# A change to a kernel

A Trainium2 kernel in Tile for eight cores. Each change is traced through the code before it is run; then its result is given, and at the end why.

## The inputs

From the reference program:

~~~python
kernel_name = 'mk_decoder_postln_d1_seqx_r8_4dee4f'
~~~

The reference program's inputs, by name, type and shape, before any split over the cores:

~~~text
x: bfloat16 [16, 56, 128]
ctx_768: bfloat16 [16, 1500, 96]
L0_attn_in_proj_w: bfloat16 [128, 288]
L0_attn_conv_w: bfloat16 [4, 1, 288]
L0_attn_conv_b: bfloat16 [288]
L0_attn_theta: bfloat16 [1, 1, 32, 4, 4]
L0_attn_decay_slopes: bfloat16 [28]
L0_attn_anchor_slopes: bfloat16 [4]
L0_attn_score_scale: bfloat16 [32]
L0_attn_deriv_logits: bfloat16 [3]
L0_attn_norm_scale: bfloat16 [32]
L0_attn_W_re: bfloat16 [16, 4]
L0_attn_W_im: bfloat16 [16, 4]
L0_attn_out_proj_w: bfloat16 [128, 128]
L0_xattn_Wq: bfloat16 [128, 128]
L0_xattn_bq: bfloat16 [128]
L0_xattn_Wk: bfloat16 [96, 128]
L0_xattn_bk: bfloat16 [128]
L0_xattn_Wv: bfloat16 [96, 128]
L0_xattn_bv: bfloat16 [128]
L0_ffn_Wr: bfloat16 [8, 128]
L0_ffn_br: bfloat16 [8]
L0_ffn_W1: bfloat16 [8, 512, 128]
L0_ffn_b1: bfloat16 [8, 512]
L0_ffn_W2: bfloat16 [8, 128, 512]
L0_ffn_b2: bfloat16 [8, 128]
L0_ffn_gamma: bfloat16 [128]
L0_ffn_beta: bfloat16 [128]
~~~

## The kernel

This version passes the check below.

~~~python
import math
import concourse.bass as bass
import concourse.tile as tile
from concourse import mybir
ACT = mybir.ActivationFunctionType
OP = mybir.AluOpType
AX = mybir.AxisListType
F32 = mybir.dt.float32
F16 = mybir.dt.float16
BF = mybir.dt.bfloat16
E = mybir.EngineType
U32 = mybir.dt.uint32
I32 = mybir.dt.int32
SHARD = ("core_a", "core_b", "hbm")
MAGIC = 12582912.0
TWO_PI = 6.283185
T = 128
def input_shard_spec():
    return {
        "x": (SHARD, None, None),
        "ctx_768": (SHARD, None, None),
        "L0_ffn_W1": (SHARD, None, None),
        "L0_ffn_b1": (SHARD, None),
        "L0_ffn_W2": (SHARD, None, None),
    }
def bcast(ap, parts):
    return ap.unsqueeze(0).broadcast_to([parts] + list(ap.shape))
def kernel(tc: tile.TileContext, ins: dict, outs: list) -> None:
    nc = tc.nc
    V, S, G, PE, SY = nc.vector, nc.scalar, nc.gpsimd, nc.tensor, nc.sync
    ins = {k: v[tuple(slice(None) for _ in v.shape)] for k, v in ins.items()}
    A = {k[8:]: v for k, v in ins.items() if k.startswith("L0_attn_")}
    X = {k[9:]: v for k, v in ins.items() if k.startswith("L0_xattn_")}
    Fn = {k[7:]: v for k, v in ins.items() if k.startswith("L0_ffn_")}
    x_in, ctx_in, out = ins["x"], ins["ctx_768"], outs[0][:, :, :]
    groups = [list(range(8))]
    with (
        tc.tile_pool(name="sb", bufs=1) as sb,
        tc.tile_pool(name="ps", bufs=1, space=bass.MemoryType.PSUM) as ps,
        tc.manual_schedule(engines={E.PE, E.Activation, E.DVE, E.SP}),
    ):
        def st(shape, dt, name):
            return sb.tile(shape, dt, name=name)
        psum = ps.tile([128, 8, 512], F32, name="psum")
        def pt(bank, shape, dt=F32):
            v = psum[0:shape[0], bank]
            v = v.bitcast(BF) if dt == BF else v
            v = v[:, 0:math.prod(shape[1:])]
            if len(shape) == 3:
                v = v.rearrange("p (a b) -> p a b", a=shape[1])
            if len(shape) == 4:
                v = v.rearrange("p (a b c) -> p a b c", a=shape[1], b=shape[2])
            return v
        x_bf = st([56, 2, 128], BF, "x_bf")
        SY.dma_start(out=x_bf[:], in_=x_in.rearrange("b l d -> l b d"))
        cw = st([4, 288], BF, "cw")
        S.dma_start(out=cw[:], in_=A["conv_w"].rearrange("j o c -> j (o c)"))
        S.preload_act_table_set("natural_log_exp_and_others")
        w_in = st([128, 288], BF, "w_in")
        SY.dma_start(out=w_in[:], in_=A["in_proj_w"])
        sl = st([T, 32], BF, "sl")
        SY.dma_start(out=sl[:, 0:28], in_=bcast(A["decay_slopes"], T))
        SY.dma_start(out=sl[:, 28:32], in_=bcast(A["anchor_slopes"], T))
        ssc = st([T, 32], BF, "ssc")
        SY.dma_start(out=ssc[:], in_=bcast(A["score_scale"], T))
        dl = st([T, 3], BF, "dl")
        SY.dma_start(out=dl[:], in_=bcast(A["deriv_logits"], T))
        th = st([T, 512], BF, "th")
        SY.dma_start(out=th[:], in_=bcast(A["theta"].flatten(), T))
        wq = st([128, 128], BF, "wq")
        SY.dma_start(out=wq[:], in_=X["Wq"])
        wk = st([96, 128], BF, "wk")
        SY.dma_start(out=wk[:], in_=X["Wk"])
        wo = st([128, 128], BF, "wo")
        SY.dma_start(out=wo[:], in_=A["out_proj_w"])
        w1 = st([128, 4, 128], BF, "w1")
        SY.dma_start(out=w1[:], in_=Fn["W1"].rearrange("e (p c) d -> p (e c) d", c=4))
        b1 = st([128, 4], BF, "b1")
        SY.dma_start(out=b1[:], in_=Fn["b1"].rearrange("e (p c) -> p (e c)", c=4))
        ctr = st([125, 2, 12, 96], BF, "ctr")
        SY.dma_start(out=ctr[:].rearrange("p b c d -> p b (c d)"), in_=ctx_in.rearrange("b (p c) d -> p b (c d)", c=12))
        w2 = st([128, 512], BF, "w2")
        SY.dma_start(out=w2[:], in_=Fn["W2"].rearrange("e d f -> d (e f)"))
        bq = st([128, 1], BF, "bq")
        SY.dma_start(out=bq[:], in_=X["bq"].unsqueeze(1))
        wv = st([96, 128], BF, "wv")
        SY.dma_start(out=wv[:], in_=X["Wv"])
        bvb = st([T, 128], BF, "bvb")
        SY.dma_start(out=bvb[:], in_=bcast(X["bv"], T))
        wr = st([8, 128], BF, "wr")
        SY.dma_start(out=wr[:], in_=Fn["Wr"])
        br = st([T, 8], BF, "br")
        SY.dma_start(out=br[:], in_=bcast(Fn["br"], T))
        b2 = st([8, 128], BF, "b2")
        SY.dma_start(out=b2[:], in_=Fn["b2"])
        gam = st([T, 128], BF, "gam")
        SY.dma_start(out=gam[:], in_=bcast(Fn["gamma"], T))
        bet = st([T, 128], BF, "bet")
        SY.dma_start(out=bet[:], in_=bcast(Fn["beta"], T))
        pool_order = tc.manual_schedule(engines={E.Pool})
        pool_order.__enter__()
        wz = st([128, 128], BF, "wz")
        V.memset(wz[:], 0.0)
        p_warm = pt(7, [128, 128])
        def warm(n):
            for _ in range(n):
                PE.matmul(p_warm[:], wz[:], wz[:], start=True, stop=True)
        idb = st([128, 128], BF, "idb")
        V.memset(idb[:], 1.0)
        G.affine_select(out=idb[:], in_=idb[:], pattern=[[1, 128]], compare_op=OP.is_equal,
                        fill=0.0, base=0, channel_multiplier=-1)
        par = st([T, 1], I32, "par")
        G.iota(par[:], pattern=[[0, 1]], base=0, channel_multiplier=1)
        cb = st([1, 288], BF, "cb")
        G.dma_start(out=cb[:], in_=A["conv_b"].unsqueeze(0))
        wri = st([4, 2, 16], BF, "wri")
        for r, k in enumerate(("W_re", "W_im")):
            G.dma_start(out=wri[:, r], in_=A[k].rearrange("(h m) o -> h (m o)", h=4))
        nsb = st([4, 2, 4], BF, "nsb")
        G.dma_start(out=nsb[:], in_=A["norm_scale"].rearrange("(r h m) -> h r m", r=2, h=4))
        xT = st([128, 128], BF, "xT")
        V.memset(xT[:], 0.0)
        zx, zg, zs = st([128, 131], BF, "zx"), st([128, 131], BF, "zg"), st([32, 131], BF, "zs")
        for z in (zx, zg, zs):
            V.memset(z[:, 0:3], 0.0)
        ones = st([1, 128], BF, "ones")
        V.memset(ones[:], 1.0)
        epst = st([128, 1], F32, "epst")
        V.memset(epst[:], 1e-5)
        hpi = st([T, 1], F32, "hpi")
        V.memset(hpi[:], math.pi / 2)
        lnb = st([128, 1], F32, "lnb")
        V.memset(lnb[:], -10.0 * math.log(2.0))
        r2c = st([T, 128], BF, "r2c")
        tri = st([T, T], BF, "tri")
        V.memset(tri[:], 1.0)
        blk = st([128, 32, 4], BF, "blk")
        V.memset(blk[:], 1.0)
        pos0 = st([T, 1], I32, "pos0")
        V.tensor_scalar(pos0[:], par[:], 63, None, OP.bitwise_and)
        npos = st([T, 32], F32, "npos")
        V.tensor_scalar(npos[:, 0:28], pos0[:].broadcast_to([T, 28]), 55.0, -55.0, OP.min, OP.add)
        V.tensor_scalar(npos[:, 28:32], pos0[:].broadcast_to([T, 4]), 55.0, -1.0, OP.min, OP.mult)
        sel = st([4, 32, 4], BF, "sel")
        V.tensor_scalar(sel[:], idb[0:4, 0:4].unsqueeze(1).broadcast_to([4, 32, 4]), -1.0, None, OP.mult)
        cen = st([128, 128], BF, "cen")
        V.tensor_scalar(cen[:], idb[:], -1.0 / 128, None, OP.add)
        idf = st([128, 128], F32, "idf")
        V.tensor_copy(idf[:], idb[:])
        G.affine_select(out=tri[:], in_=tri[:], pattern=[[1, T]], compare_op=OP.is_ge,
                        fill=0.0, base=0, channel_multiplier=-1)
        G.memset(tri[0:64, 64:128], 0.0)
        cwT = st([128, 3, 4], F32, "cwT")
        dg = st([128, 4, 128], BF, "dg")
        wns4 = st([4, 8, 4], BF, "wns4")
        def pool_mid():
            G.tensor_tensor(dg[:], idb[:].unsqueeze(1).broadcast_to([128, 4, 128]), cwT[:, 1].unsqueeze(2).broadcast_to([128, 4, 128]), OP.mult)
            G.affine_select(out=blk[:], in_=blk[:], pattern=[[-4, 32], [0, 4]], compare_op=OP.is_ge,
                            fill=0.0, base=0, channel_multiplier=1)
            G.affine_select(out=blk[:], in_=blk[:], pattern=[[4, 32], [0, 4]], compare_op=OP.is_ge,
                            fill=0.0, base=3, channel_multiplier=-1)
            G.tensor_tensor(wns4[:], wri[:].rearrange("p r (m o) -> p (r m) o", o=4),
                            nsb[:].rearrange("p r m -> p (r m)").unsqueeze(2).broadcast_to([4, 8, 4]), OP.mult)
        p_wn = pt(4, [128, 32], F32)
        wns = st([128, 8, 4], BF, "wns")
        bd = st([128, 8, 32, 4], BF, "bd")
        wn_mm = lambda: PE.matmul(p_wn[:], sel[:].rearrange("p k h -> p (k h)"), wns4[:].rearrange("p r o -> p (r o)"), start=True, stop=True)
        wn_cp = lambda: V.tensor_copy(wns[:].rearrange("p r o -> p (r o)"), p_wn[:])
        def pool_bd(r):
            G.tensor_tensor(bd[:, 4 * r:4 * r + 4], blk[:].unsqueeze(1).broadcast_to([128, 4, 32, 4]),
                            wns[:, 4 * r:4 * r + 4].unsqueeze(2).broadcast_to([128, 4, 32, 4]), OP.mult)
        w1m = st([128, 4, 128], BF, "w1m")
        def make_w1m():
            G.tensor_tensor(w1m[:, :, 0:127], w1[:, :, 0:127], w1[:, :, 127:128].broadcast_to([128, 4, 127]), OP.subtract)
            G.tensor_copy(w1m[:, :, 127], b1[:])
        bqx = st([128, 128], BF, "bqx")
        iot = st([T, 8], F32, "iot")
        warm(6)
        p_xT = pt(0, [128, 2, 64], BF)
        for b in range(2):
            PE.transpose(p_xT[:, b, 0:56], x_bf[:, b], idb[0:56, 0:56])
        p_cw = pt(3, [128, 3, 4], BF)
        for n in (2, 0, 1):
            c = min(128, 288 - 128 * n)
            PE.transpose(p_cw[0:c, n], cw[:, 128 * n:128 * n + c], idb[0:4, 0:4])
        V.tensor_copy(xT[:].rearrange("d (b l) -> d b l", b=2)[:, :, 0:56], p_xT[:, :, 0:56])
        V.tensor_copy(cwT[0:32, 2], p_cw[0:32, 2])
        V.tensor_copy(cwT[:, 0:2], p_cw[:, 0:2])
        ds = st([32, 4, 32], BF, "ds")
        V.tensor_tensor(ds[:], idb[0:32, 0:32].unsqueeze(1).broadcast_to([32, 4, 32]), cwT[0:32, 2].unsqueeze(2).broadcast_to([32, 4, 32]), OP.mult)
        dx = st([128, 4, 128], BF, "dx")
        for j in range(4):
            V.tensor_scalar(dx[:, j], idb[:], cwT[:, 0, j:j + 1], None, OP.mult)
        pool_mid()
        xTv = xT[:]
        p_zs, p_zx, p_zg = pt(4, [32, T]), pt(0, [128, T]), pt(6, [128, T])
        PE.matmul(p_zs[:], w_in[:, 256:288], xTv, start=True, stop=True)
        PE.matmul(p_zx[:], w_in[:, 0:128], xTv, start=True, stop=True)
        PE.matmul(p_zg[:], w_in[:, 128:256], xTv, start=True, stop=True)
        S.copy(zs[:, 3:131], p_zs[:])
        S.copy(zx[:, 3:131], p_zx[:])
        na = st([T, 32], F32, "na")
        S.activation(na[:], sl[:], ACT.Abs)
        sp = st([T, 32], F32, "sp")
        V.scalar_tensor_tensor(sp[:], sl[:], 0.0, npos[:], OP.max, OP.mult)
        p_sr = pt(5, [T, 32], F32)
        p_x = pt(1, [T, 128], F32)
        p_g = pt(2, [128, T], F32)
        for j in range(4):
            PE.matmul(p_sr[:], zs[:, j:j + T], ds[:, j], start=j == 0, stop=False)
        PE.matmul(p_sr[:], ones[:], cb[:, 256:288], start=False, stop=True)
        PE.matmul(p_x[:], ones[:], cb[:, 0:128], start=True, stop=False)
        for j in range(4):
            PE.matmul(p_x[:], zx[:, j:j + T], dx[:, j], start=False, stop=j == 3)
        xv = p_x[:]
        warm(6)
        spe = st([T, 32], F32, "spe")
        S.activation(spe[:], na[:], ACT.Exp, scale=-1.0)
        spl = st([T, 32], F32, "spl")
        S.activation(spl[:], spe[:], ACT.Ln, bias=1.0)
        S.copy(zg[:, 3:131], p_zg[:])
        s1 = st([T, 32], F32, "s1")
        V.tensor_tensor(s1[:], p_sr[:], ssc[:], OP.mult)
        s2 = st([T, 32], F32, "s2")
        V.tensor_scalar(s2[:], s1[:], 20.0, -20.0, OP.min, OP.max)
        dmx = st([T, 1], F32, "dmx")
        V.tensor_reduce(dmx[:], dl[:], AX.X, OP.max, negate=True)
        dec = st([T, 32], F32, "dec")
        V.tensor_tensor(dec[:], spl[:], npos[:], OP.mult)
        s3 = st([T, 32], F32, "s3")
        V.tensor_tensor(s3[:], s2[:], sp[:], OP.add)
        arg = st([T, 32], F32, "arg")
        V.tensor_tensor(arg[:], dec[:], s3[:], OP.add)
        de = st([T, 3], F32, "de")
        dsum = st([T, 1], F32, "dsum")
        S.activation(de[:], dl[:], ACT.Exp, bias=dmx[:], accum_out=dsum[:])
        pwx = st([T, 32, 4], BF, "pwx")
        S.activation(pwx[:], arg[:].unsqueeze(2).broadcast_to([T, 32, 4]), ACT.Exp)
        S.preload_act_table_set("silu_and_others")
        ph = st([T, 4, 128], F32, "ph")
        rr = st([T, 4, 128], F32, "rr")
        uu = st([T, 4, 128], F16, "uu")
        ua = st([T, 4, 128], F16, "ua")
        sc = st([T, 2, 2, 2, 128], BF, "sc")
        rem = st([T, 2, 4, 128], BF, "rem")
        thv = th[:].rearrange("t (k m) -> t m k", m=4)
        hsl = [slice(0, 2), slice(2, 4)]
        i16 = mybir.dt.int16
        for hs in hsl:
            V.scalar_tensor_tensor(ph[:, hs], xv.unsqueeze(1).broadcast_to([T, 2, 128]), 1.0 / (2 * math.pi), thv[:, hs], OP.mult, OP.mult)
        for hs in hsl:
            V.tensor_scalar(rr[:, hs], ph[:, hs], MAGIC, MAGIC, OP.add, OP.subtract)
        pl = st([T, 128], F32, "pl")
        pl2 = st([T, 128], F32, "pl2")
        pp = st([T, 128], BF, "pp")
        V.tensor_tensor(uu[:, 0:2], ph[:, 0:2], rr[:, 0:2], OP.subtract)
        V.tensor_scalar(pl[:], xv, de[:, 2:3], de[:, 1:2], OP.mult, OP.subtract)
        V.tensor_scalar(ua[:, 0:2].bitcast(i16), uu[:, 0:2].bitcast(i16), 0x7FFF, None, OP.bitwise_and)
        V.tensor_tensor(uu[:, 2:4], ph[:, 2:4], rr[:, 2:4], OP.subtract)
        V.tensor_tensor(pl2[:], pl[:], xv, OP.mult)
        V.tensor_scalar(ua[:, 2:4].bitcast(i16), uu[:, 2:4].bitcast(i16), 0x7FFF, None, OP.bitwise_and)
        for h, hs in enumerate(hsl):
            S.activation(sc[:, h, 1], uu[:, hs], ACT.Sin, scale=TWO_PI)
            S.activation(sc[:, h, 0], ua[:, hs], ACT.Sin, scale=-TWO_PI, bias=hpi[:])
        scl = 1.0 / math.sqrt(128.0)
        p_den = pt(3, [128, T], F32)
        PE.matmul(p_den[:], pwx[:].rearrange("t k h -> t (k h)"), tri[:], start=True, stop=True)
        warm(3)
        for j in range(4):
            PE.matmul(p_g[:], dg[:, j], zg[:, j:j + T], start=j == 0, stop=False)
        PE.matmul(p_g[:], cb[:, 128:256], ones[:], start=False, stop=True)
        ctxT = st([96, 2, 12, 125], BF, "ctxT")
        def ctx_tr(i):
            p = pt((5, 6, 4)[i], [96, 2, 4, 128], BF)
            for b in range(2):
                for c in range(4):
                    PE.transpose(p[:, b, c, 0:125], ctr[:, b, 4 * i + c], idb[0:125, 0:125])
            return p
        p_w3 = pt(6, [128, 3, 128], F32)
        PE.matmul(p_w3[:, 0], wq[:], cen[:], start=True, stop=True)
        PE.matmul(p_w3[:, 1], wo[:], idb[:], start=True, stop=True)
        PE.matmul(p_w3[:, 2, 0:96], wk[:], idb[0:96, 0:96], start=True, stop=True)
        wn_mm()
        warm(11)
        wn_cp()
        V.scalar_tensor_tensor(pp[:], pl2[:], de[:, 0:1], pwx[:].rearrange("t k h -> t (k h)"), OP.subtract, OP.mult)
        pool_bd(0)
        pool_bd(1)
        G.tensor_copy(bqx[:], bq[:].broadcast_to([128, 128]))
        make_w1m()
        wrc = st([8, 128], F32, "wrc")
        wrm = st([8, 2], F32, "wrm")
        wrT = st([128, 8], F32, "wrT")
        G.iota(iot[:], pattern=[[1, 8]], base=0, channel_multiplier=0, allow_small_or_imprecise_dtypes=True)
        gt = st([128, T], F32, "gt")
        S.activation(gt[:], p_g[:], ACT.Silu)
        w3 = st([128, 3, 128], BF, "w3")
        wqT, woT, wkT = w3[:, 0], w3[:, 1], w3[:, 2, 0:96]
        S.copy(w3[:].rearrange("p a b -> p (a b)")[:, 0:352], p_w3[:].rearrange("p a b -> p (a b)")[:, 0:352])
        S.preload_act_table_set("natural_log_exp_and_others")
        for h in range(2):
            V.tensor_tensor(rem[:, h], sc[:, h].rearrange("t r m k -> t (r m) k"), pp[:].unsqueeze(1).broadcast_to([T, 4, 128]), OP.mult)
        dn = st([128, T], F32, "dn")
        V.tensor_scalar(dn[:], p_den[:], 1e-4, dsum[:], OP.max, OP.mult)
        dn3 = st([128, T], F32, "dn3")
        num = st([128, 2, 4, T], BF, "num")
        sq = st([128, 2, 4, T], BF, "sq")
        p_n = []
        for h in range(2):
            p = pt(h, [128, 4, T])
            for m in range(4):
                PE.matmul(p[:, m], rem[:, h, m], tri[:], start=True, stop=True)
            p_n.append(p)
        p_a = pt(4, [128, 96], F32)
        PE.matmul(p_a[:], wqT, wkT, start=True, stop=True)
        wa = st([128, 96], BF, "wa")
        p_t0 = ctx_tr(0)
        V.tensor_copy(num[:, 0], p_n[0][:])
        S.activation(sq[:, 1], p_n[1][:], ACT.Square)
        V.scalar_tensor_tensor(dn3[:], dn[:], 32e-5, dn[:], OP.mult, OP.mult)
        V.tensor_tensor(sq[:, 0], num[:, 0], num[:, 0], OP.mult)
        V.tensor_copy(num[:, 1], p_n[1][:])
        S.copy(wa[:], p_a[:])
        wrj = st([8, 128], F32, "wrj")
        S.activation(wrj[:], wr[:], ACT.Copy, accum_out=wrm[:, 0:1])
        G.tensor_scalar(wrm[:, 1:2], wrm[:, 0:1], -1.0 / 128, None, OP.mult)
        G.tensor_scalar(wrc[:], wr[:], wrm[:, 1:2], None, OP.add)
        pool_order.__exit__(None, None, None)
        warm(6)
        p_y = pt(2, [128, T], F32)
        p_ms = pt(3, [128, T], F32)
        blkf = blk[:].rearrange("p k o -> p (k o)")
        order = [(h, r, m) for h in range(2) for r in range(2) for m in range(2)]
        def y_mm(h):
            for n, (r, m) in enumerate([(0, 0), (0, 1), (1, 0), (1, 1)]):
                PE.matmul(p_y[:], bd[:, 4 * r + 2 * h + m].rearrange("p k o -> p (k o)"), num[:, h, 2 * r + m],
                          start=h == 0 and n == 0, stop=h == 1 and n == 3)
        PE.matmul(p_ms[:], idf[:], dn3[:], start=True, stop=False)
        for n in range(4):
            PE.matmul(p_ms[:], blkf, sq[:, 0, n], start=False, stop=False)
        for n in range(4):
            PE.matmul(p_ms[:], blkf, sq[:, 1, n], start=False, stop=n == 3)
        y_mm(0)
        y_mm(1)
        p_b = pt(4, [128, 2, 96], F32)
        PE.matmul(p_b[:, 0], woT, wa[:], start=True, stop=True)
        PE.matmul(p_b[:, 1], bqx[:], wkT, start=True, stop=True)
        wsh = st([128, 8, 128], BF, "wsh")
        wall = st([128, 8, 8, 128], BF, "wall")
        cwo = st([128, 2, 96], BF, "cwo")
        lv = st([128, T], F32, "lv")
        S.activation(lv[:], p_ms[:], ACT.Ln, scale=2.0 ** -25)
        gr = st([128, T], F32, "gr")
        S.activation(gr[:], lv[:], ACT.Exp, scale=-0.5, bias=lnb[:])
        S.copy(cwo[:], p_b[:])
        S.copy(ctxT[:, :, 0:4], p_t0[:, :, :, 0:125])
        yg0 = st([128, T], F32, "yg0")
        V.tensor_tensor(yg0[:], p_y[:], gt[:], OP.mult)
        yg = st([128, T], BF, "yg")
        V.tensor_tensor(yg[:], yg0[:], gr[:], OP.mult)
        p_o = pt(0, [T, 128], F32)
        PE.matmul(p_o[:], xTv, idb[:], start=True, stop=False)
        p_q = pt(1, [96, T], F32)
        PE.matmul(p_q[:], wa[:], xTv, start=True, stop=False)
        p_t1 = ctx_tr(1)
        PE.matmul(p_o[:], yg[:], wo[:], start=False, stop=True)
        PE.matmul(p_q[:], cwo[:, 0], yg[:], start=False, stop=False)
        p_t2 = ctx_tr(2)
        p_w = pt(5, [128, 8, 128], BF)
        for c in range(4):
            PE.transpose(p_w[:, c], w1m[:, c], idb[:])
            PE.transpose(p_w[:, 4 + c], w2[:, c::4], idb[:])
        cnt = [0]
        def stats(src, eps=epst[:]):
            i = cnt[0] = cnt[0] + 1
            bs = st([T, 6], F32, f"bs{i}")
            V.bn_stats(bs[:], src)
            mv = st([T, 2], F32, f"mv{i}")
            V.bn_aggr(mv[:], bs[:])
            l = st([T, 1], F32, f"ll{i}")
            S.activation(l[:], mv[:, 1:2], ACT.Ln, bias=eps)
            return mv, l
        def rstd(l):
            rs = st([T, 1], F32, f"rs{cnt[0]}")
            S.activation(rs[:], l[:], ACT.Exp, scale=-0.5)
            return rs
        mv1, l1 = stats(p_o[:])
        V.tensor_copy(ctxT[:, :, 4:8], p_t1[:, :, :, 0:125])
        sd1 = st([T, 1], F32, "sd1")
        S.activation(sd1[:], l1[:], ACT.Exp, scale=0.5)
        rs1 = rstd(l1)
        zc = st([T, 96], BF, "zc")
        V.tensor_scalar(zc[:], cwo[:, 1], sd1[:], None, OP.mult)
        PE.matmul(p_q[:], zc[:], idb[:], start=False, stop=True)
        p_wr = pt(6, [128, 8], F32)
        PE.transpose(p_wr[:], wrc[:], idf[0:8, 0:8])
        S.copy(ctxT[:, :, 8:12], p_t2[:, :, :, 0:125])
        qk = st([96, T], BF, "qk")
        V.tensor_scalar(qk[:], p_q[:], scl, None, OP.mult)
        V.tensor_copy(wrT[:], p_wr[:])
        S.copy(wsh[:], p_w[:])
        with tc.collective(replica_groups=groups, shared_outs=[wall[:]], sems=1) as cc:
            (recv,) = cc.sems
            inc = cc.remote_dma_broadcast_einops(wall[:].rearrange("p e c f -> p e (c f)"), wsh[:].rearrange("p c f -> p (c f)"),
                                                 remote_sem=recv, repeat="R p f -> S p R f")
            cc.wait_inc(recv, inc, acquire=[wall[:]])
        nm = st([T, 3], F32, "nm")
        nb = st([T, 3], F32, "nb")
        ssum = st([T, 3], F32, "ssum")
        ex = st([T, 12, 125], BF, "ex")
        exT = st([125, 12, T], BF, "exT")
        octT = st([96, 3, T], BF, "octT")
        x1 = st([T, 128], F32, "x1")
        x1v = st([T, 128], F32, "x1v")
        p_s = [pt(b, [T, 500]) for b in (2, 3, 1)]
        p_e = [pt(b, [125, 4, T], BF) for b in (4, 6, 5)]
        p_oc = [pt(b, [96, T]) for b in (2, 3, 0)]
        p_O = [pt(b, [T, 128]) for b in (1, 2, 3)]
        def scores(i):
            for b in range(2):
                PE.matmul(p_s[i][64 * b:64 * b + 64], qk[:, 64 * b:64 * b + 64], ctxT[:, b, 4 * i:4 * i + 4].rearrange("d c p -> d (c p)"),
                          start=True, stop=True)
        def smax(i):
            V.tensor_reduce(nm[:, i:i + 1], p_s[i], AX.X, OP.max, negate=True)
            if i == 0:
                V.tensor_tensor(nb[:, 0:1], nm[:, 0:1], rs1[:], OP.mult)
            else:
                V.scalar_tensor_tensor(nb[:, i:i + 1], nm[:, i:i + 1], rs1[:], nb[:, i - 1:i], OP.mult, OP.min)
        def sexp(i):
            S.activation(ex[:, 4 * i:4 * i + 4].rearrange("q c p -> q (c p)"), p_s[i], ACT.Exp, bias=nb[:, i:i + 1],
                         scale=rs1[:], accum_out=ssum[:, i:i + 1])
        def extr(i):
            for c in range(4):
                PE.transpose(p_e[i][:, c], ex[:, 4 * i + c], idb[:])
        def excp(i, ts=slice(0, T)):
            V.tensor_copy(exT[:, 4 * i:4 * i + 4, ts], p_e[i][:, :, ts])
        def pctx(i, bs=(0, 1)):
            for b in bs:
                for c in range(4):
                    PE.matmul(p_oc[i][:, 64 * b:64 * b + 64], ctr[:, b, 4 * i + c], exT[:, 4 * i + c, 64 * b:64 * b + 64], start=c == 0, stop=c == 3)
        def pv(i):
            PE.matmul(p_O[i], octT[:, i], wv[:], start=True, stop=True)
        V.tensor_scalar(x1[:], p_o[:], mv1[:, 0:1], rs1[:], OP.subtract, OP.mult)
        scores(0)
        scores(1)
        scores(2)
        warm(10)
        smax(0)
        sexp(0)
        smax(1)
        sexp(1)
        smax(2)
        sexp(2)
        ff = st([T, 2], F32, "ff")
        S.activation(ff[:], nb[:, 0:2], ACT.Exp, scale=-1.0, bias=nb[:, 2:3])
        extr(0)
        warm(6)
        excp(0)
        extr(1)
        warm(2)
        V.tensor_tensor(x1v[:], x1[:], bvb[:], OP.add)
        excp(1)
        pctx(0)
        extr(2)
        S.copy(octT[:, 0], p_oc[0])
        pctx(1)
        sa = st([T, 3], F32, "sa")
        V.scalar_tensor_tensor(sa[:, 0:1], ssum[:, 0:1], ff[:, 0:1], ssum[:, 2:3], OP.mult, OP.add)
        excp(2, slice(0, 64))
        V.scalar_tensor_tensor(sa[:, 1:2], ssum[:, 1:2], ff[:, 1:2], sa[:, 0:1], OP.mult, OP.add)
        excp(2, slice(64, T))
        S.copy(octT[:, 1], p_oc[1])
        pv(0)
        pctx(2, (0,))
        pctx(2, (1,))
        pv(1)
        o0 = st([T, 128], F32, "o0")
        S.activation(o0[:], p_O[0], ACT.Copy, scale=ff[:, 0:1])
        S.copy(octT[:, 2], p_oc[2])
        a0 = st([T, 128], F32, "a0")
        V.scalar_tensor_tensor(a0[:], x1v[:], sa[:, 1:2], o0[:], OP.mult, OP.add)
        a1 = st([T, 128], F32, "a1")
        V.scalar_tensor_tensor(a1[:], p_O[1], ff[:, 1:2], a0[:], OP.mult, OP.add)
        warm(3)
        pv(2)
        warm(9)
        r2 = st([T, 128], F32, "r2")
        V.tensor_tensor(r2[:], p_O[2], a1[:], OP.add)
        V.scalar_tensor_tensor(sa[:, 2:3], sa[:, 1:2], 1e-5, sa[:, 1:2], OP.mult, OP.mult)
        mv2, l2 = stats(r2[:], sa[:, 2:3])
        S.activation(r2c[:, 127:128], l2[:], ACT.Exp, scale=0.5)
        p_r2 = pt(4, [128, T], F32)
        PE.transpose(p_r2[:], r2[:], idf[:])
        warm(6)
        r2T = st([128, T], F32, "r2T")
        V.tensor_copy(r2T[:], p_r2[:])
        V.tensor_scalar(r2c[:, 0:127], r2[:, 0:127], mv2[:, 0:1], None, OP.subtract)
        rs2 = rstd(l2)
        p_lg = pt(6, [T, 8], F32)
        PE.matmul(p_lg[:], r2T[:], wrT[:], start=True, stop=True)
        p_x2b = pt(1, [128, T], BF)
        PE.transpose(p_x2b[:], r2c[:], idb[:])
        x2T = st([128, T], BF, "x2T")
        S.copy(x2T[:], p_x2b[:])
        warm(2)
        hT = st([128, 8, 4, T], BF, "hT")
        p_h = [None] * 8
        def first(e):
            p_h[e] = pt((0, 2, 3, 1)[e % 4], [128, 4, T])
            for c in range(4):
                PE.matmul(p_h[e][:, c], wall[:, e, c], x2T[:], start=True, stop=True)
        def relu(e, eng):
            if eng is S:
                S.activation(hT[:, e], p_h[e][:], ACT.Relu)
            else:
                V.tensor_scalar(hT[:, e], p_h[e][:], 0.0, None, OP.max)
        p_oe = [None] * 8
        def second(e):
            p_oe[e] = pt((5, 4, 6)[e % 3], [T, 128])
            for c in range(4):
                PE.matmul(p_oe[e][:], hT[:, e, c], wall[:, e, 4 + c], start=c == 0, stop=c == 3)
        x2 = st([T, 128], F32, "x2")
        xbt = st([T, 128], F32, "xbt")
        lg = st([T, 8], F32, "lg")
        V.scalar_tensor_tensor(lg[:], p_lg[:], rs2[:], br[:], OP.mult, OP.add)
        mx = st([T, 8], F32, "mx")
        V.max(mx[:], lg[:])
        nm1 = st([T, 1], F32, "nm1")
        V.tensor_scalar(nm1[:], mx[:, 0:1], -1.0, None, OP.mult)
        ix = st([T, 8], U32, "ix")
        V.max_index(ix[:], mx[:], lg[:])
        ew = st([T, 1], F32, "ew")
        S.activation(ew[:], mx[:, 1:2], ACT.Exp, bias=nm1[:])
        G.tensor_scalar(x2[:], r2[:], mv2[:, 0:1], rs2[:], OP.subtract, OP.mult)
        G.tensor_tensor(xbt[:], x2[:], bet[:], OP.add)
        ixf = st([T, 2], F32, "ixf")
        V.tensor_copy(ixf[:], ix[:, 0:2])
        ra = st([T, 8], F32, "ra")
        rb = st([T, 8], F32, "rb")
        rw = st([T, 8], F32, "rw")
        rwb = st([T, 8], F32, "rwb")
        ew1 = st([T, 1], F32, "ew1")
        V.tensor_scalar(ew1[:], ew[:], 1.0, None, OP.add)
        V.tensor_scalar(ra[:], iot[:], ixf[:, 0:1], None, OP.is_equal)
        tw1 = st([T, 1], F32, "tw1")
        V.reciprocal(tw1[:], ew1[:])
        V.tensor_scalar(rb[:], iot[:], ixf[:, 1:2], ew[:], OP.is_equal, OP.mult)
        rab = st([T, 8], F32, "rab")
        V.tensor_tensor(rab[:], ra[:], rb[:], OP.add)
        V.tensor_scalar(rw[:], rab[:], tw1[:], rs2[:], OP.mult, OP.mult)
        V.tensor_scalar(rwb[:], rab[:], tw1[:], None, OP.mult)
        acc = [None, None]
        def combine(e):
            old, nacc = acc[e % 2], st([T, 128], F32, f"acc{e}")
            V.scalar_tensor_tensor(nacc[:], p_oe[e], rw[:, e:e + 1], old, OP.mult, OP.add)
            acc[e % 2] = nacc[:]
        accb = st([T, 128], F32, "accb")
        acc[0], acc[1] = x2[:], accb[:]
        p_rT = psum[0:8, 7, 128:256]
        p_b2 = psum[0:T, 7, 256:384]
        rT = st([8, T], BF, "rT")
        for e in range(4):
            first(e)
        relu(0, S)
        relu(1, S)
        second(0)
        first(4)
        PE.transpose(p_rT, rwb[:], idf[:])
        relu(2, S)
        relu(3, V)
        second(1)
        first(5)
        S.copy(rT[:], p_rT)
        PE.matmul(p_b2, rT[:], b2[:], start=True, stop=True)
        relu(4, S)
        S.copy(accb[:], p_b2)
        combine(0)
        second(2)
        first(6)
        combine(1)
        relu(5, S)
        second(3)
        relu(6, S)
        first(7)
        relu(7, S)
        for e in range(4, 8):
            combine(e - 2)
            second(e)
        combine(6)
        combine(7)
        accs = st([T, 128], F32, "accs")
        V.tensor_tensor(accs[:], acc[0], acc[1], OP.add)
        acc = accs[:]
        mv3, l3 = stats(acc)
        rs3 = rstd(l3)
        y4 = st([T, 128], F32, "y4")
        V.scalar_tensor_tensor(y4[:], acc, mv3[:, 0:1], gam[:], OP.subtract, OP.mult)
        y5 = st([T, 128], F32, "y5")
        V.scalar_tensor_tensor(y5[:], y4[:], rs3[:], xbt[:], OP.mult, OP.add)
        mv4, l4 = stats(y5[:])
        rs4 = rstd(l4)
        mine = st([T, 128], BF, "mine")
        V.tensor_scalar(mine[:], y5[:], mv4[:, 0:1], rs4[:], OP.subtract, OP.mult)
        every = st([64, 8, 2, 128], BF, "every")
        with tc.collective(replica_groups=groups, shared_outs=[every[:]], sems=1) as cc:
            (recv,) = cc.sems
            inc = cc.remote_dma_broadcast_einops(every[:], mine[:], remote_sem=recv, repeat="R (p q) f -> S p R q f", sizes={"q": 2})
            cc.wait_inc(recv, inc, acquire=[every[:]])
        for b in range(2):
            (SY, S)[b].dma_start(out=out.rearrange("(r b) (l q) d -> b l r (q d)", b=2, q=2)[b],
                                 in_=every[32 * b:32 * b + 28].rearrange("p r q d -> p r (q d)"))
~~~

## The check

Each version is built for the chip and then run in the instruction-level simulator with its race detector on. The run must end, and the outputs must be finite and agree with the reference within bounds. A version can fail by a data race, a semaphore race, a deadlock, NaN or inf, wrong values, a read of memory that it has not written, or a refusal by the build. The simulator fills memory that was never written with NaN and refuses most reads of bytes that still belong to an earlier tile. Tile gives a tile its slot at its first write; tiles of one tag take their slots in the order in which the code first writes them, while other ready work may be reordered; a deadlock over slots is found when the kernel is built. The race detector takes semaphore waits and drains, with what follows from them, as order. Queue order serves between TensorE's matmuls and transposes, except in the row-tile case below; on another engine it does not order a compute instruction's write after an earlier compute instruction's read, whatever the distance. It also counts as data races, when nothing orders them, two engines on one PSUM bank and 32-partition quadrant, reads included; two matmuls from different row tiles of one tiling mode into one bank and quadrant; and two Pool instructions in which different Q7 cores both read or both write the same 16 partitions, the cores being counted from each operand's start partition. A wait on an engine's compute instruction covers its earlier compute instructions. Most reads of SBUF or PSUM bytes last written under another tensor's name are refused, padding included.

## Change 1, to the kernel above

~~~diff
--- before.py
+++ after.py
@@ -15,6 +15,7 @@
 MAGIC = 12582912.0
 TWO_PI = 6.283185
 T = 128
+C = 112
 def input_shard_spec():
     return {
         "x": (SHARD, None, None),
@@ -123,6 +124,8 @@
         zx, zg, zs = st([128, 131], BF, "zx"), st([128, 131], BF, "zg"), st([32, 131], BF, "zs")
         for z in (zx, zg, zs):
             V.memset(z[:, 0:3], 0.0)
+        yg = st([128, T], BF, "yg")
+        V.memset(yg[:], 0.0)
         ones = st([1, 128], BF, "ones")
         V.memset(ones[:], 1.0)
         epst = st([128, 1], F32, "epst")
@@ -153,14 +156,16 @@
         cwT = st([128, 3, 4], F32, "cwT")
         dg = st([128, 4, 128], BF, "dg")
         wns4 = st([4, 8, 4], BF, "wns4")
-        def pool_mid():
+        def pool_dg():
             G.tensor_tensor(dg[:], idb[:].unsqueeze(1).broadcast_to([128, 4, 128]), cwT[:, 1].unsqueeze(2).broadcast_to([128, 4, 128]), OP.mult)
+        def pool_wns4():
+            G.tensor_tensor(wns4[:], wri[:].rearrange("p r (m o) -> p (r m) o", o=4),
+                            nsb[:].rearrange("p r m -> p (r m)").unsqueeze(2).broadcast_to([4, 8, 4]), OP.mult)
+        def pool_blk():
             G.affine_select(out=blk[:], in_=blk[:], pattern=[[-4, 32], [0, 4]], compare_op=OP.is_ge,
                             fill=0.0, base=0, channel_multiplier=1)
             G.affine_select(out=blk[:], in_=blk[:], pattern=[[4, 32], [0, 4]], compare_op=OP.is_ge,
                             fill=0.0, base=3, channel_multiplier=-1)
-            G.tensor_tensor(wns4[:], wri[:].rearrange("p r (m o) -> p (r m) o", o=4),
-                            nsb[:].rearrange("p r m -> p (r m)").unsqueeze(2).broadcast_to([4, 8, 4]), OP.mult)
         p_wn = pt(4, [128, 32], F32)
         wns = st([128, 8, 4], BF, "wns")
         bd = st([128, 8, 32, 4], BF, "bd")
@@ -191,7 +196,7 @@
         dx = st([128, 4, 128], BF, "dx")
         for j in range(4):
             V.tensor_scalar(dx[:, j], idb[:], cwT[:, 0, j:j + 1], None, OP.mult)
-        pool_mid()
+        pool_dg()
         xTv = xT[:]
         p_zs, p_zx, p_zg = pt(4, [32, T]), pt(0, [128, T]), pt(6, [128, T])
         PE.matmul(p_zs[:], w_in[:, 256:288], xTv, start=True, stop=True)
@@ -205,15 +210,14 @@
         V.scalar_tensor_tensor(sp[:], sl[:], 0.0, npos[:], OP.max, OP.mult)
         p_sr = pt(5, [T, 32], F32)
         p_x = pt(1, [T, 128], F32)
-        p_g = pt(2, [128, T], F32)
+        p_g = pt(2, [128, 2, 56])
         for j in range(4):
             PE.matmul(p_sr[:], zs[:, j:j + T], ds[:, j], start=j == 0, stop=False)
         PE.matmul(p_sr[:], ones[:], cb[:, 256:288], start=False, stop=True)
         PE.matmul(p_x[:], ones[:], cb[:, 0:128], start=True, stop=False)
         for j in range(4):
             PE.matmul(p_x[:], zx[:, j:j + T], dx[:, j], start=False, stop=j == 3)
-        xv = p_x[:]
-        warm(6)
+        warm(8)
         spe = st([T, 32], F32, "spe")
         S.activation(spe[:], na[:], ACT.Exp, scale=-1.0)
         spl = st([T, 32], F32, "spl")
@@ -246,29 +250,36 @@
         thv = th[:].rearrange("t (k m) -> t m k", m=4)
         hsl = [slice(0, 2), slice(2, 4)]
         i16 = mybir.dt.int16
+        xv = st([T, 128], F32, "xv")
+        V.tensor_copy(xv[:], p_x[:])
         for hs in hsl:
-            V.scalar_tensor_tensor(ph[:, hs], xv.unsqueeze(1).broadcast_to([T, 2, 128]), 1.0 / (2 * math.pi), thv[:, hs], OP.mult, OP.mult)
+            V.scalar_tensor_tensor(ph[:, hs], xv[:].unsqueeze(1).broadcast_to([T, 2, 128]), 1.0 / (2 * math.pi), thv[:, hs], OP.mult, OP.mult)
         for hs in hsl:
             V.tensor_scalar(rr[:, hs], ph[:, hs], MAGIC, MAGIC, OP.add, OP.subtract)
-        pl = st([T, 128], F32, "pl")
-        pl2 = st([T, 128], F32, "pl2")
+        pl = st([T, 3, 128], F32, "pl")
         pp = st([T, 128], BF, "pp")
-        V.tensor_tensor(uu[:, 0:2], ph[:, 0:2], rr[:, 0:2], OP.subtract)
-        V.tensor_scalar(pl[:], xv, de[:, 2:3], de[:, 1:2], OP.mult, OP.subtract)
-        V.tensor_scalar(ua[:, 0:2].bitcast(i16), uu[:, 0:2].bitcast(i16), 0x7FFF, None, OP.bitwise_and)
-        V.tensor_tensor(uu[:, 2:4], ph[:, 2:4], rr[:, 2:4], OP.subtract)
-        V.tensor_tensor(pl2[:], pl[:], xv, OP.mult)
-        V.tensor_scalar(ua[:, 2:4].bitcast(i16), uu[:, 2:4].bitcast(i16), 0x7FFF, None, OP.bitwise_and)
+        G.tensor_scalar(pl[:, 0], xv[:], de[:, 2:3], de[:, 1:2], OP.mult, OP.subtract)
+        G.tensor_tensor(pl[:, 1], pl[:, 0], xv[:], OP.mult)
+        pool_wns4()
+        G.tensor_scalar(pl[:, 2], pl[:, 1], de[:, 0:1], None, OP.subtract)
+        G.tensor_tensor(pp[:], pl[:, 2], pwx[:].rearrange("t k h -> t (k h)"), OP.mult)
+        pool_blk()
+        for hs in hsl:
+            V.tensor_tensor(uu[:, hs], ph[:, hs], rr[:, hs], OP.subtract)
+            V.tensor_scalar(ua[:, hs].bitcast(i16), uu[:, hs].bitcast(i16), 0x7FFF, None, OP.bitwise_and)
         for h, hs in enumerate(hsl):
             S.activation(sc[:, h, 1], uu[:, hs], ACT.Sin, scale=TWO_PI)
             S.activation(sc[:, h, 0], ua[:, hs], ACT.Sin, scale=-TWO_PI, bias=hpi[:])
         scl = 1.0 / math.sqrt(128.0)
-        p_den = pt(3, [128, T], F32)
-        PE.matmul(p_den[:], pwx[:].rearrange("t k h -> t (k h)"), tri[:], start=True, stop=True)
+        tri3 = tri[:].rearrange("p (b l) -> p b l", b=2)[:, :, 0:56]
+        p_den = pt(3, [128, 2, 56])
+        PE.matmul(p_den, pwx[:].rearrange("t k h -> t (k h)"), tri3, start=True, stop=True)
+        p_den = pt(3, [128, C])
         warm(3)
         for j in range(4):
-            PE.matmul(p_g[:], dg[:, j], zg[:, j:j + T], start=j == 0, stop=False)
-        PE.matmul(p_g[:], cb[:, 128:256], ones[:], start=False, stop=True)
+            PE.matmul(p_g, dg[:, j], zg[:, j:j + T].rearrange("p (b l) -> p b l", b=2)[:, :, 0:56], start=j == 0, stop=False)
+        PE.matmul(p_g, cb[:, 128:256], ones[:].rearrange("p (b l) -> p b l", b=2)[:, :, 0:56], start=False, stop=True)
+        p_g = pt(2, [128, C])
         ctxT = st([96, 2, 12, 125], BF, "ctxT")
         def ctx_tr(i):
             p = pt((5, 6, 4)[i], [96, 2, 4, 128], BF)
@@ -281,9 +292,8 @@
         PE.matmul(p_w3[:, 1], wo[:], idb[:], start=True, stop=True)
         PE.matmul(p_w3[:, 2, 0:96], wk[:], idb[0:96, 0:96], start=True, stop=True)
         wn_mm()
-        warm(11)
+        warm(13)
         wn_cp()
-        V.scalar_tensor_tensor(pp[:], pl2[:], de[:, 0:1], pwx[:].rearrange("t k h -> t (k h)"), OP.subtract, OP.mult)
         pool_bd(0)
         pool_bd(1)
         G.tensor_copy(bqx[:], bq[:].broadcast_to([128, 128]))
@@ -292,45 +302,39 @@
         wrm = st([8, 2], F32, "wrm")
         wrT = st([128, 8], F32, "wrT")
         G.iota(iot[:], pattern=[[1, 8]], base=0, channel_multiplier=0, allow_small_or_imprecise_dtypes=True)
-        gt = st([128, T], F32, "gt")
+        gt = st([128, C], F32, "gt")
         S.activation(gt[:], p_g[:], ACT.Silu)
+        S.preload_act_table_set("natural_log_exp_and_others")
+        dn = st([128, C], F32, "dn")
+        V.tensor_scalar(dn[:], p_den[:], 1e-4, dsum[:], OP.max, OP.mult)
+        dn3 = st([128, C], F32, "dn3")
+        V.scalar_tensor_tensor(dn3[:], dn[:], 32e-5, dn[:], OP.mult, OP.mult)
+        for h in range(2):
+            V.tensor_tensor(rem[:, h], sc[:, h].rearrange("t r m k -> t (r m) k"), pp[:].unsqueeze(1).broadcast_to([T, 4, 128]), OP.mult)
+        num = st([128, 2, 4, C], BF, "num")
+        sq = st([128, 2, 4, C], BF, "sq")
+        p_n = []
+        for h in range(2):
+            p = pt(h, [128, 4, C])
+            for m in range(4):
+                PE.matmul(p[:, m].rearrange("p (b l) -> p b l", b=2), rem[:, h, m], tri3, start=True, stop=True)
+            p_n.append(p)
+        V.tensor_copy(num[:, 0], p_n[0][:])
+        S.activation(sq[:, 1], p_n[1][:], ACT.Square)
+        V.tensor_tensor(sq[:, 0], num[:, 0], num[:, 0], OP.mult)
+        V.tensor_copy(num[:, 1], p_n[1][:])
         w3 = st([128, 3, 128], BF, "w3")
         wqT, woT, wkT = w3[:, 0], w3[:, 1], w3[:, 2, 0:96]
         S.copy(w3[:].rearrange("p a b -> p (a b)")[:, 0:352], p_w3[:].rearrange("p a b -> p (a b)")[:, 0:352])
-        S.preload_act_table_set("natural_log_exp_and_others")
-        for h in range(2):
-            V.tensor_tensor(rem[:, h], sc[:, h].rearrange("t r m k -> t (r m) k"), pp[:].unsqueeze(1).broadcast_to([T, 4, 128]), OP.mult)
-        dn = st([128, T], F32, "dn")
-        V.tensor_scalar(dn[:], p_den[:], 1e-4, dsum[:], OP.max, OP.mult)
-        dn3 = st([128, T], F32, "dn3")
-        num = st([128, 2, 4, T], BF, "num")
-        sq = st([128, 2, 4, T], BF, "sq")
-        p_n = []
-        for h in range(2):
-            p = pt(h, [128, 4, T])
-            for m in range(4):
-                PE.matmul(p[:, m], rem[:, h, m], tri[:], start=True, stop=True)
-            p_n.append(p)
-        p_a = pt(4, [128, 96], F32)
-        PE.matmul(p_a[:], wqT, wkT, start=True, stop=True)
-        wa = st([128, 96], BF, "wa")
-        p_t0 = ctx_tr(0)
-        V.tensor_copy(num[:, 0], p_n[0][:])
-        S.activation(sq[:, 1], p_n[1][:], ACT.Square)
-        V.scalar_tensor_tensor(dn3[:], dn[:], 32e-5, dn[:], OP.mult, OP.mult)
-        V.tensor_tensor(sq[:, 0], num[:, 0], num[:, 0], OP.mult)
-        V.tensor_copy(num[:, 1], p_n[1][:])
-        S.copy(wa[:], p_a[:])
         wrj = st([8, 128], F32, "wrj")
         S.activation(wrj[:], wr[:], ACT.Copy, accum_out=wrm[:, 0:1])
         G.tensor_scalar(wrm[:, 1:2], wrm[:, 0:1], -1.0 / 128, None, OP.mult)
         G.tensor_scalar(wrc[:], wr[:], wrm[:, 1:2], None, OP.add)
         pool_order.__exit__(None, None, None)
-        warm(6)
-        p_y = pt(2, [128, T], F32)
-        p_ms = pt(3, [128, T], F32)
+        p_t0 = ctx_tr(0)
+        p_y = pt(2, [128, C])
+        p_ms = pt(3, [128, C])
         blkf = blk[:].rearrange("p k o -> p (k o)")
-        order = [(h, r, m) for h in range(2) for r in range(2) for m in range(2)]
         def y_mm(h):
             for n, (r, m) in enumerate([(0, 0), (0, 1), (1, 0), (1, 1)]):
                 PE.matmul(p_y[:], bd[:, 4 * r + 2 * h + m].rearrange("p k o -> p (k o)"), num[:, h, 2 * r + m],
@@ -340,24 +344,28 @@
             PE.matmul(p_ms[:], blkf, sq[:, 0, n], start=False, stop=False)
         for n in range(4):
             PE.matmul(p_ms[:], blkf, sq[:, 1, n], start=False, stop=n == 3)
+        p_a = pt(4, [128, 96], F32)
+        PE.matmul(p_a[:], wqT, wkT, start=True, stop=True)
+        wa = st([128, 96], BF, "wa")
         y_mm(0)
         y_mm(1)
+        wsh = st([128, 8, 128], BF, "wsh")
+        wall = st([128, 8, 8, 128], BF, "wall")
+        cwo = st([128, 2, 96], BF, "cwo")
+        lv = st([128, C], F32, "lv")
+        S.activation(lv[:], p_ms[:], ACT.Ln, scale=2.0 ** -25)
+        S.copy(wa[:], p_a[:])
+        gr = st([128, C], F32, "gr")
+        S.activation(gr[:], lv[:], ACT.Exp, scale=-0.5, bias=lnb[:])
         p_b = pt(4, [128, 2, 96], F32)
         PE.matmul(p_b[:, 0], woT, wa[:], start=True, stop=True)
         PE.matmul(p_b[:, 1], bqx[:], wkT, start=True, stop=True)
-        wsh = st([128, 8, 128], BF, "wsh")
-        wall = st([128, 8, 8, 128], BF, "wall")
-        cwo = st([128, 2, 96], BF, "cwo")
-        lv = st([128, T], F32, "lv")
-        S.activation(lv[:], p_ms[:], ACT.Ln, scale=2.0 ** -25)
-        gr = st([128, T], F32, "gr")
-        S.activation(gr[:], lv[:], ACT.Exp, scale=-0.5, bias=lnb[:])
         S.copy(cwo[:], p_b[:])
         S.copy(ctxT[:, :, 0:4], p_t0[:, :, :, 0:125])
-        yg0 = st([128, T], F32, "yg0")
+        yg0 = st([128, C], F32, "yg0")
         V.tensor_tensor(yg0[:], p_y[:], gt[:], OP.mult)
-        yg = st([128, T], BF, "yg")
-        V.tensor_tensor(yg[:], yg0[:], gr[:], OP.mult)
+        yg3 = lambda v: v.rearrange("p (b l) -> p b l", b=2)
+        V.tensor_tensor(yg3(yg[:])[:, :, 0:56], yg3(yg0[:]), yg3(gr[:]), OP.mult)
         p_o = pt(0, [T, 128], F32)
         PE.matmul(p_o[:], xTv, idb[:], start=True, stop=False)
         p_q = pt(1, [96, T], F32)
~~~

### Trace

1. The diff by hunk.
 - `C = 112` is a new constant.
 - `yg` [128,128] bf16 is created early and memset to 0 on VectorE.
 - `pool_mid` is split into `pool_dg`, `pool_wns4` and `pool_blk`.
 - `p_g` becomes [128,2,56] in bank 2; `warm` counts change (bank 7).
 - `xv` becomes an SBUF copy of `p_x` (bank 1).
 - The `pl`/`pp` chain moves from VectorE to Pool, with one tile `pl` [128,3,128].
 - `p_den` (bank 3) and `p_g` take a 2x56 view of their moving operand and are then renamed as [128,112].
 - `gt`, `dn`, `dn3`, `num`, `sq`, `p_n` (banks 0, 1), `p_y` (2), `p_ms` (3), `lv`, `gr`, `yg0` shrink to 112 columns.
 - `w3`, `p_a`, `wa`, `p_b` and `ctx_tr(0)` move later; the unused `order` goes.
 - The final `yg` write covers only columns 0..55 of each half.

2. Names. `pool_mid()` had one call, now `pool_dg()`. `pl2` had two uses, both replaced. `order` has no reader; `pool_order` is a different object. The later `yg = st(...)` is removed, so one tile carries the name. All uses of `xv` are below its new definition. Nothing dangles.

3. Does Pool write everything before its readers? Traced order on Pool: `pool_dg()`, then `pl[:, 0]`, `pl[:, 1]`, `pool_wns4()`, `pl[:, 2]`, `pp`, `pool_blk()`, `pool_bd(0)`, `pool_bd(1)`. `wn_mm()` reads `wns4` and comes after `pool_wns4()`. `pool_bd` reads `blk`, written by `pool_blk()`, and `wns`, written by `wn_cp()`, traced before `pool_bd(0)`. `blkf` is read by `p_ms` matmuls much later. `dg` precedes the `p_g` matmuls. Each reader has its writer above it.

4. Are the new Pool operands legal? The Trainium skill page on PSUM says GpSimd cannot touch PSUM. The lines read `xv[:]`, `de`, `pl`, `pwx`, all in SBUF: `V.tensor_copy(xv[:], p_x[:])` is what takes the data out of bank 1. Pointer scalars `de[:, 2:3]` and `de[:, 1:2]` are both fp32. The mixed fp32 and bf16 product into bf16 `pp` has the same form as the `dg` product. Arithmetic: pl0 = xv*de2 - de1; pl1 = pl0*xv; pl2 = pl1 - de0; pp = pl2*pwx. That equals the removed `(pl2 - de0)*pwx`.

5. Q7 cores: could two Pool instructions touch the same 16 partitions from different cores? Every new operand starts at partition 0: `pl`, `xv`, `pp` on 128 partitions, `wns4`, `wri`, `nsb` on 4. Core k therefore serves the same partitions each time, and the read-after-write steps carry the semaphores that the framework adds.

6. Could the order on the engines close a cycle? VectorE stops at `wn_cp()`, which needs `wn_mm()`, which needs `wns4`, which on Pool is behind `pl[:, 1]`. That needs `xv` (VectorE, before `wn_cp`) and `de` (ScalarE, `Exp` before the table switch). ScalarE's `Silu` needs `p_g`, traced earlier on TensorE. TensorE then runs `p_n`, needing `rem` from VectorE, which needs `pp` and `sc`, both earlier. `p_a` needs `w3`, a ScalarE copy issued after `Square` on `p_n[1]`; those matmuls precede `p_a`. `p_b` needs `wa`, whose copy follows `lv`, which needs `p_ms`, issued before `p_a`. All waits point back in trace order, so no cycle.

7. Moving-operand shapes. `tri3` is [128,2,56] with half step 64: columns 0..55 and 64..119. `p_den` [128,2,56] is contiguous, 112 columns; reading it as [128,112] gives the same bytes. `p_n` is 4*112 = 448 fp32, under 512. For m=0 the slice is 0..111, m=1 112..223, m=3 336..447; each splits into 2x56. `zg[:, j:j + T]` for j=3 is columns 3..130, in range of 131; its second half begins at 64+3. `ones` [1,128] gives [1,2,56]. Output and input shapes agree everywhere, partition on dim 0 alone.

8. Accumulation. `p_g`: j=0 has `start`, the `cb` matmul ends it; bank 2 has no other group open. `p_ms`: the `idf` by `dn3` matmul starts over 112 columns, then 8 matmuls of 112. `p_y` starts at h=0, n=0, stops at h=1, n=3. `p_a` now falls between `p_ms` and `p_y`, but in bank 4, so `first_mm` there clears only bank 4. `ctx_tr(0)` in bank 5 has no open group since `p_sr` ended.

9. Bank collisions. Bank 4 runs `p_zs`, `p_wn`, `p_a`, `p_b`, then `ctx_tr(2)`; each write follows a ScalarE or VectorE read traced above it. Bank 1: `p_x` is read by VectorE's copy, then `p_n[1]` is written, read by ScalarE `Square` and VectorE `tensor_copy`, then `p_q`. All go through the one tile `psum`, for which same-bank pairs on two engines are serialized. Closed.

10. Unwritten bytes: `yg` is read whole by `PE.matmul(p_o[:], yg[:], wo[:])`. Columns 56..63 and 120..127 are never written by the product; `V.memset(yg[:], 0.0)` covers them. `num` and `sq` are filled by 448-column copies for both h. `dn`, `dn3`, `gt`, `lv`, `gr`, `yg0` are written whole over 112.

11. Do zero padding rows make NaN? There `xT` is 0 and `yg` is 0, so a `p_o` row is exactly 0 and its variance 0. `stats` adds `epst` 1e-5 before `Ln`, so `rs1` is about 316 and `sd1` about 0.00316. `p_q` is then only the `zc` term, and `rs1` undoes `sd1` in the scores. `x1` = 0, finite. Later stages see finite rows, with eps in every logarithm. The output takes `every[32 * b:32 * b + 28]`, 56 rows per batch, leaving padding out.

12. Do valid columns lose anything? `tri` is causal, so outputs at l<56 sum t<=l, and `tri[0:64, 64:128]` is 0. Columns 64..119 are the second batch, placed at 56..111; `yg3` puts them back at 64..119. `gt`, `gr` and `p_y` all share the compact order.

13. ScalarE tables: both `Sin` and `Silu` precede the `natural_log_exp_and_others` preload; `Square`, `Copy`, `Ln`, `Exp` follow, as before. No switch is wrong.

14. Weighing: no fault was found. The riskiest new access is the full read of `yg`, closed by the early memset; next is the 3-D moving operand `tri3`, whose element count and partition step are legal. A builder refusal of that 3-D form is the residual doubt. The forecast is a pass.

Verdict before the run: it passes the check (chance of passing: 88 in 100).

### Result

The version passed the check.

## Why change 1 passed

A near version read memory that it had not written, or went out of bounds:

~~~text
concourse.bass_interp.WorkerFailure: Worker process crashed during simulation: 1 (exit code 1), 2 (exit code 1), 3 (exit code 1), 4 (exit code 1), 5 (exit code 1), 6 (exit code 1), 7 (exit code 1), 8 (exit code 1)
Worker 1 raised RuntimeError: Attempt to read data for sbuf tensor wa_395 (id: 94) accessed memory that's uninitialized
(The other workers' errors are in this exception's `raised`, and on stderr.)
~~~

From that version to this one:

~~~diff
--- before.py
+++ after.py
@@ -350,7 +350,4 @@
         y_mm(0)
         y_mm(1)
-        p_b = pt(4, [128, 2, 96], F32)
-        PE.matmul(p_b[:, 0], woT, wa[:], start=True, stop=True)
-        PE.matmul(p_b[:, 1], bqx[:], wkT, start=True, stop=True)
         wsh = st([128, 8, 128], BF, "wsh")
         wall = st([128, 8, 8, 128], BF, "wall")
@@ -361,4 +358,7 @@
         gr = st([128, C], F32, "gr")
         S.activation(gr[:], lv[:], ACT.Exp, scale=-0.5, bias=lnb[:])
+        p_b = pt(4, [128, 2, 96], F32)
+        PE.matmul(p_b[:, 0], woT, wa[:], start=True, stop=True)
+        PE.matmul(p_b[:, 1], bqx[:], wkT, start=True, stop=True)
         S.copy(cwo[:], p_b[:])
         S.copy(ctxT[:, :, 0:4], p_t0[:, :, :, 0:125])
~~~

The delicate point is the order of two lines around `wa`. Change 1 moves `S.copy(wa[:], p_a[:])` from just after `V.tensor_copy(num[:, 1], p_n[1][:])` to after `S.activation(lv[:], p_ms[:], ACT.Ln, scale=2.0 ** -25)`, so `wa` is written later in the code than before. Its first reader is `PE.matmul(p_b[:, 0], woT, wa[:], start=True, stop=True)`.

The rule comes from the code's tracing model: dependencies are tracked over earlier accesses as the code issues them, so a read traced above the only write gets no wait. In the near version the `p_b` block stood directly after `y_mm(1)`, above that copy. Its message names the tensor: `wa_395` was read while uninitialized. The message names no instruction, but of the two matmuls that read `wa` only this one stood above the copy there; the two differing hunks move only the `p_b` lines.

In this version the block stands below the `gr` activation, so the copy is traced first and the matmul waits for it. The later reader, `PE.matmul(p_q[:], wa[:], xTv, start=True, stop=False)`, is below it in both versions. The same order keeps bank 4 right: `p_b` overwrites `p_a`'s bank only after the copy has read it. Columns 56 to 63 and 120 to 127 of `yg`, read whole by the `p_o` matmul, are covered by the early `V.memset(yg[:], 0.0)`.

On a chip. No chip run of this version is shown, and a pass in the simulator leaves that open.

The trace in hindsight. The forecast was right. Step 6 decided it: "`p_b` needs `wa`, whose copy follows `lv`", together with its remark that all waits point back in trace order. Step 9 adds that each write of bank 4 follows the read traced above it. Step 10 calls the writes of `sq` copies, though they are a `Square` activation and a `tensor_tensor` product.

The weighing in step 14 names the `yg` memset and `tri3` as the riskiest accesses and leaves out the `wa` copy, which the near version's failure shows to be the sensitive spot. The result settles step 14's open doubt, that the builder might refuse the 2x56 moving operand: it was built and ran in the simulator.

To carry over. When a change moves a producing copy later in the code, check that every reader of that tile, here the matmul on `wa`, is still traced below it, since a read above the only write gets no dependency.
